# A change to a kernel

A Trainium2 kernel in raw Bass. Each change is traced through the code before it is run; then its result is given, and at the end why.

## The inputs

From the reference program:

~~~python
kernel_name = 'mk_flamingo_gated_d1_seqx_r8_808dc8'
~~~

The reference program's inputs, by name, type and shape:

~~~text
x: float32 [2, 512, 128]
ctx_1024: float32 [2, 32, 128]
g_xattn: float32 [1]
g_ffn: float32 [1]
L0_xattn_Wq: float32 [128, 128]
L0_xattn_bq: float32 [128]
L0_xattn_Wk: float32 [128, 128]
L0_xattn_bk: float32 [128]
L0_xattn_Wv: float32 [128, 128]
L0_xattn_bv: float32 [128]
L0_xattn_Wo: float32 [128, 128]
L0_ffn_Wg: float32 [8, 128]
L0_ffn_W1: float32 [8, 128, 512]
L0_ffn_b1: float32 [8, 512]
L0_ffn_W2: float32 [8, 512, 128]
L0_ffn_b2: float32 [8, 128]
~~~

## The kernel

This version passes the check below. Parts that the changes do not touch are left out, as marked.

~~~python
from contextlib import ExitStack
import concourse.bass as bass
from concourse import mybir
ALU = mybir.AluOpType
ACT = mybir.ActivationFunctionType
AX = mybir.AxisListType
F32 = mybir.dt.float32
F16 = mybir.dt.float16
I32 = mybir.dt.int32
U32 = mybir.dt.uint32
BF16 = mybir.dt.bfloat16
LN_EPS = 1e-5
# ... lines 13 to 16 left out
W_SCALE = 256.0
H_SCALE = 16.0
B2_SCALE = 256.0
def gated_block(nc, x, ctx_in, g_xattn, g_ffn, Wq, bq, Wk, bk, Wv, bv, Wo, Wg, W1, b1, W2, b2, out):
    B, N, D = x.shape
    M = ctx_in.shape[1]
    H = 16
    HD = D // H
    E, _, I = W1.shape
    P = 128
    T = N // P
    G = H * M // P
    HG = H // G
    C = I // P
    VC = HG * HD + HG
# ... lines 32 to 47 stand in the diff
        def sem(name):
            return stack.enter_context(nc.semaphore(name))
        bank = [stack.enter_context(nc.psum_tensor(f"bank{i}", [P, 512], F32)) for i in range(8)]
        ones = sb("ones", [P, P], F32)
# ... lines 52 to 56 left out
        neg_sel = sb("neg_sel", [MAX_ROWS, G, HG, M], BF16)
        expert_no = sb("expert_no", [P, E], F32)
        ident_h = sb("ident_h", [P, P], F16)
# ... lines 60 to 69 stand in the diff
        wvo_sb = sb("wvo_sb", [P, 2, D], F32)
# ... lines 71 to 77 left out
        wvT, woT, smallT = turned[:, 0:D], turned[:, D:2 * D], turned[:, C_SMALL:C_SMALL + R_ALL]
# ... lines 79 to 84 left out
        half_gate = sb("half_gate", [P, 2], F32)
# ... lines 86 to 108 left out
        p_hi = sb("p_hi", [P, B, G, N], F16)
        p_lo = sb("p_lo", [P, B, G, N], F16)
        r_den = sb("r_den", [P, B, T, G, HG], F32)
        o32 = xln
        o_hi = sb("o_hi", [P, B, N], F16)
        o_lo = sb("o_lo", [P, B, N], F16)
# ... lines 115 to 171 stand in the diff
            sem(n) for n in ("ident_done", "head_mask_done", "sel33_done", "ones33_done", "warm_done",
# ... lines 173 to 189 left out
        pv_ps, o_done, oT_ps, o_hi_done, o_lo_done, attn_ps = (
            sem(n) for n in ("pv_ps", "o_done", "oT_ps", "o_hi_done", "o_lo_done", "attn_ps"))
        zln_done, zT_ps, zT_done, rows_done = (sem(n) for n in ("zln_done", "zT_ps", "zT_done", "rows_done"))
# ... lines 193 to 205 stand in the diff
        tok = x.rearrange("b (p t) d -> p b t d", t=T)
# ... lines 207 to 222 left out
        route_bank = bank[6]
# ... lines 224 to 234 stand in the diff
        @block.sync
        def _(sp):
            sp.dma_start(wk_sb[:, :], Wk).then_inc(ld_wk, 16)
# ... lines 238 to 249 left out
            for e in range(E):
                sp.dma_start(raw1[:, e, :], W1[e]).then_inc(ld_w[e], 16)
                sp.dma_start(raw2[:, e, :].rearrange("p (c d) -> p c d", c=C),
                             W2[e].rearrange("(c p) d -> p c d", p=P)).then_inc(ld_w[e], 16)
            sp.wait_ge(b2_cleared, 1)
# ... lines 255 to 294 stand in the diff
                tiles = slice(half * T // 2, (half + 1) * T // 2)
                sp.wait_ge(out_done, half + 2)
                sp.dma_start(out_tok[:, 1, tiles], out_sb[:, 1, tiles]).then_inc(stored, 16)
            sp.wait_ge(stored, 16 * 3)
        @block.gpsimd
        def _(pool):
# ... lines 301 to 327 left out
            gp.affine_select(out=neg_sel[:, :, :, :], in_=neg_sel[:, :, :, :], pattern=[[-HG, G], [-1, HG], [0, M]],
                             compare_op=ALU.not_equal, fill=-1.0, base=0, channel_multiplier=1).then_inc(pool_step, 1)
            gp.affine_select(out=group_mask[:, :, :], in_=group_mask[:, :, :], pattern=[[0, G], [-M, HG]],
                             compare_op=ALU.is_ge, fill=0.0, base=0, channel_multiplier=1).then_inc(pool_step, 1)
            rstd_of(0)
# ... lines 333 to 339 stand in the diff
                             channel_multiplier=1).then_inc(neg_sel_done, 1)
            gp.affine_select(out=group_mask[:, :, :], in_=group_mask[:, :, :], pattern=[[0, G], [M, HG]],
# ... lines 342 to 347 stand in the diff
                    raw, hi, lo = ((raw1, W1_HI, W1_LO), (raw2, W2_HI, W2_LO))[n]
                    pool.wait_ge(w_hi_act, 2 * e + n + 1)
                    gp.tensor_scalar(raw[:, e, :], raw[:, e, :], W_SCALE, 0.0, ALU.mult, ALU.add).then_inc(w_step, 1)
# ... lines 351 to 357 stand in the diff
            v_ = v32[:, :, :].rearrange("p b (h d) -> p b h d", h=H)
            gp.tensor_tensor(v_, v_, group_mask[:, :, :].rearrange("p g h -> p (g h)").unsqueeze(1).unsqueeze(3)
                             .to_broadcast(heads), ALU.mult).then_inc(v_step, 1)
# ... lines 361 to 363 left out
            gp.tensor_tensor(v_hi, v_, unit[:, :].rearrange("p (u c) -> p u c", c=HG * HD),
                             ALU.mult).then_inc(v_step, 1)
# ... lines 366 to 425 stand in the diff
            act.dma_start(ctx_sb[:, :], ctx_in.rearrange("b m d -> (b m) d")).then_inc(ld_ctx, 16)
            def halves_high(dst, b, ready, done):
                for half, cols in enumerate(HALVES):
# ... lines 429 to 432 left out
            def weights_high(e, *which):
                act.wait_ge(ld_w[e], 32)
                for n in which or range(2):
                    raw, hi = ((raw1, W1_HI), (raw2, W2_HI))[n]
                    ac.activation(wall_e[:, e, hi:hi + I], raw[:, e, :], ACT.Copy, scale=W_SCALE).then_inc(w_hi_act, 1)
# ... lines 438 to 455 left out
            def o_high(b):
                halves_high(o_hi, b, oT_ps, o_hi_done)
            def z_whole(b):
                for half, cols in enumerate(HALVES):
                    act.wait_ge(zT_ps, 2 * b + half + 1)
                    ac.copy(zT[:, b, cols], half_bank[half][:, 0:N // 2]).then_inc(zT_done, 1)
# ... lines 462 to 470 stand in the diff
                        turn_bank[m % 2][:, 0:k * P].bitcast(F16)).then_inc(turn_done, 1)
            def gelus(n):
# ... lines 473 to 485 stand in the diff
            ac.copy(wkT[:, :], wkT_bank).then_inc(wkT_done, 1)
            act.wait_ge(ctxT_ps, 1)
            ac.copy(ctxT[:, :], ctxT_bank).then_inc(ctxT_done, 1)
# ... lines 489 to 519 left out
            p_high(0, 3)
# ... lines 521 to 527 stand in the diff
            act.wait_ge(bias_col_done, 2)
            for g in range(G):
# ... lines 530 to 559 stand in the diff
            def product(out_, a_hi, a_lo, b_hi, b_lo, start=True, stop=True):
                te.matmul(out_, a_hi, b_hi, start=start, stop=False, skip_group_check=True)
                te.matmul(out_, a_hi, b_lo, start=False, stop=False, skip_group_check=True)
# ... lines 563 to 653 left out
            def attention_out(b):
                for half in range(2):
                    pe.wait_ge(o_hi_done, 2 * b + half + 1)
                    pe.wait_ge(o_lo_done, 2 * b + half + 1)
                    for u in range(2):
                        rows = slice((2 * half + u) * P, (2 * half + u + 1) * P)
# ... lines 660 to 662 left out
            def router(b):
# ... lines 664 to 681 stand in the diff
                                       pick[:, b, t, k, :].unsqueeze(1).to_broadcast([P, T - t, E]), start=False,
# ... lines 683 to 717 stand in the diff
                    t_ = product(up_bank[n % 3][:, cols], w[:, W1_HI + c * P:W1_HI + (c + 1) * P],
# ... lines 719 to 731 stand in the diff
                pe.wait_ge(lo_done, n + 1)
                for c in range(C):
# ... lines 734 to 807 left out
                less_maxima(1, g)
# ... lines 809 to 833 stand in the diff
            count = [0]
            def link(ins):
                count[0] += 1
                ins.then_inc(dve_step, 1)
                dve.wait_ge(dve_step, count[0])
# ... lines 839 to 883 left out
            def b2_low():
                dve.wait_ge(b2_hi_done, 1)
                at = wall_e[32:33, :, B2_AT:B2_AT + D]
                ve.scalar_tensor_tensor(out=at, in0=b2_sb[32:33, :, :], scalar=B2_SCALE, in1=at, op0=ALU.mult,
                                        op1=ALU.subtract).then_inc(b2_done, 1)
            def gate_constants():
                dve.wait_ge(tanh_done, 1)
                ve.tensor_scalar(half_gate[:, 0:1], tanh_g[:, 1:2], 0.5 / (H_SCALE * W_SCALE), None, ALU.mult)
                link(ve.tensor_scalar(half_gate[:, 1:2], tanh_g[:, 1:2], -0.5 / (H_SCALE * W_SCALE), None, ALU.mult))
            def p_low(b, g):
                if (b, g) in P_HI_DVE:
                    dve.wait_ge(exp_done, b * G + g + 1)
                    ve.tensor_copy(p_hi[:, b, g, :], p32[:, b, g, :]).then_inc(p_hi_dve, 1)
                    dve.wait_ge(p_hi_dve, P_HI_DVE.index((b, g)) + 1)
                else:
                    dve.wait_ge(p_hi_done, b * G + g + 1 - sum(at < (b, g) for at in P_HI_DVE))
                ve.tensor_tensor(p_lo[:, b, g, :], p32[:, b, g, :], p_hi[:, b, g, :],
                                 ALU.subtract).then_inc(p_lo_done, 1)
# ... lines 902 to 916 left out
            def residual(b):
                for half in range(2):
                    tiles = slice(2 * half, 2 * half + 2)
                    dve.wait_ge(attn_ps, 2 * b + half + 1)
                    link(ve.scalar_tensor_tensor(
                        out=x1[:, b, tiles].rearrange("p t d -> p (t d)"), in0=half_bank[half][:, 0:N // 2],
                        scalar=1.0 / (O_SCALE * WO_SCALE), in1=x_sb[:, b, tiles].rearrange("p t d -> p (t d)"),
                        op0=ALU.mult, op1=ALU.add))
                    i_ = stats_of(x1, b, 2 * half, 2 * half + 1)
# ... lines 926 to 942 stand in the diff
                wide = [P, T, K2, E]
                ve.tensor_tensor(pick[:, b, 0:T, :, :],
                                 expert_no[:, :].unsqueeze(1).unsqueeze(1).to_broadcast(wide),
                                 top8_at[:, b, :, 0:K2].unsqueeze(3).to_broadcast(wide),
                                 ALU.is_equal).then_inc(pick_done, 1)
                ve.tensor_tensor(gap[:, b, :], top8[:, b, :, 0], top8[:, b, :, 1], ALU.subtract).then_inc(gap_done, 1)
            def locate(b):
                dve.wait_ge(pick_done, b + 1)
# ... lines 951 to 982 stand in the diff
                    dve.wait_ge(down_ps, n - 2)
# ... lines 984 to 986 left out
                ve.scalar_tensor_tensor(out=h_lo[:, k, :, :], in0=h32[k][:, :, :], scalar=H_SCALE,
                                        in1=h_hi[:, k, :, :], op0=ALU.mult, op1=ALU.subtract).then_inc(lo_done, 1)
# ... lines 989 to 1013 stand in the diff
# ... lines 1014 to 1048 left out
            maxima(1, 3)
# ... lines 1050 to 1085 stand in the diff
    import numpy as np
# ... lines 1087 to 1093 left out
        args.append(nc.dram_tensor(name, a.shape, mybir.dt.from_np(a.dtype), kind="ExternalInput").ap())
# ... lines 1095 to 1098 left out
~~~

## The check

Each version is built for the chip and then run in the instruction-level simulator with its race detector on. The run must end, and the outputs must be finite and agree with the reference within bounds. A version can fail by a data race, a semaphore race, a deadlock, NaN or inf, wrong values, a read of memory that it has not written, or a refusal by the build. The simulator fills memory that was never written with NaN and refuses most reads of bytes that still belong to an earlier tile.

## Change 1, to the kernel above

~~~diff
--- before.py
+++ after.py
@@ -32,16 +32,22 @@
     BIAS_ROWS = 33
     MAX_ROWS = 32 + H
     K2 = 2
-    SPARE = (N * K2 - E) // P
+    SPARE = (B * N * K2 - E) // P
     NB = E + SPARE
-    NBLK = B * NB
+    RING = 7
+    CAP = B * N
+    CHUNKS = CAP // P
+    RW = D + 2
+    ID_AT, GATE_AT = D, D + 1
+    ON_DVE = (4, 5, 6, 7)
+    ON_POOL = (0, 1, 2, 3)
     W1_HI, W1_LO, W2_HI, W2_LO, B2_AT, B1_AT = 0, I, 2 * I, 3 * I, 4 * I, 4 * I + D
     WR = B1_AT + 2 * C
     B2_ROWS = 33
     assert (B, N, D, M, E, I) == (2, 512, 128, 32, 8, 512)
     R_WG, R_B1, R_ALL = 0, E, E + E * C
     C_SMALL = 2 * D
-    assert NB * P >= N * K2 and SPARE == 7
+    assert NB * P >= B * N * K2 and SPARE == 15 and CHUNKS == 8
     with ExitStack() as stack:
         def sb(name, shape, dt):
             return stack.enter_context(nc.sbuf_tensor(name, shape, dt))
@@ -60,10 +66,10 @@
         before = sb("before", [P, P], F16)
         ones_h = sb("ones_h", [P, P], F16)
         b2_rows = sb("b2_rows", [P, P], F16)
-        fills = sb("fills", [P, E, 4], F32)
-        spare_of = sb("spare_of", [P, E, E, 4], F32)
-        spare_end = sb("spare_end", [1, SPARE, E - 1], F32)
-        zeros = sb("zeros", [P, 2 * D], F16)
+        fills = sb("fills", [1, E, CHUNKS - 1], F32)
+        below = sb("below", [1, E, E], F32)
+        spare_no = sb("spare_no", [1, SPARE, E - 1], F32)
+        spare_next = sb("spare_next", [1, SPARE], F32)
         x_sb = sb("x_sb", [P, B, T, D], F32)
         ctx_sb = sb("ctx_sb", [B * M, D], F32)
         wk_sb = sb("wk_sb", [P, D], F32)
@@ -115,57 +121,58 @@
         x1 = sb("x1", [P, B, T, D], F32)
         zln = xln
         zT = k_bd[:, :, :, :].rearrange("p b h m -> p b (h m)")
-        rows = sb("rows", [P, B, T, 2 * D], F16)
+        rows = sb("rows", [P, B, T, K2, RW], U32)
+        rows_h, rows_f, rows_i = (rows[:, :, :, :, :].bitcast(dt) for dt in (F16, F32, I32))
         logits = sb("logits", [P, B, T, E], F32)
         top8 = sb("top8", [P, B, T, E], F32)
         top8_at = sb("top8_at", [P, B, T, E], U32)
         pick = sb("pick", [P, B, T + 1, K2, E], F16)
         gap = sb("gap", [P, B, T], F32)
         th = sb("th", [P, B, T], F32)
-        w_1 = sb("w_1", [P, B, T], F32)
-        w_2 = sb("w_2", [P, B, T], F32)
-        fuller = sb("fuller", [P, E, 4], F32)
-        spare_cnt = sb("spare_cnt", [P, E, E, 4], F32)
-        spare_at = sb("spare_at", [P, B, E], F32)
-        moved = sb("moved", [P, T, E], F32)
-        place = sb("place", [P, T, E], F32)
         picked = sb("picked", [P, T, K2, E], F32)
         inside = sb("inside", [P, T, K2], F32)
         slot = sb("slot", [P, B, T, K2], U32)
-        ends = sb("ends", [1, SPARE, E - 1], F32)
-        spare_n = sb("spare_n", [1, SPARE], F32)
-        spare_e = sb("spare_e", [1, B, SPARE], I32)
+        fuller = sb("fuller", [1, E, CHUNKS - 1], F32)
+        spares = sb("spares", [1, E], F32)
+        spares_below = sb("spares_below", [1, E, E], F32)
+        spare_first = sb("spare_first", [1, E], F32)
+        reached = sb("reached", [1, SPARE, E - 1], F32)
+        spare_expert = sb("spare_expert", [1, SPARE], F32)
+        spare_base = sb("spare_base", [1, SPARE], F32)
+        spare_chunk = sb("spare_chunk", [1, SPARE], F32)
+        spare_v = sb("spare_v", [1, SPARE], I32)
         raw1 = sb("raw1", [P, E, I], F32)
         raw2 = sb("raw2", [P, E, C * D], F32)
         wall = sb("wall", [P, E * WR // 2], U32)
-        spare_raw = sb("spare_raw", [P, SPARE * WR // 2], U32)
+        spare_raw = sb("spare_raw", [P, RING * WR // 2], U32)
         wall_e = wall[:, :].bitcast(F16).rearrange("p (e w) -> p e w", e=E)
-        spare_w = spare_raw[:, :].bitcast(F16).rearrange("p (j w) -> p j w", j=SPARE)
+        spare_w = spare_raw[:, :].bitcast(F16).rearrange("p (j w) -> p j w", j=RING)
         unit = sb("unit", [P, B * D], F32)
-        z_rows = sb("z_rows", [P, B, NB, 2 * D], F16)
-        zTb = raw1[:, :, :].rearrange("p e i -> p (e i)").bitcast(F16)[:, 0:NBLK * 2 * P].rearrange(
-            "p (n h t) -> p n h t", n=NBLK, h=2)
+        z_rows = sb("z_rows", [P, NB, RW], U32)
+        z_h, z_f = (z_rows[:, :, :].bitcast(dt) for dt in (F16, F32))
+        zTb = raw1[:, :, :].rearrange("p e i -> p (e i)").bitcast(F16)[:, 0:NB * 2 * P].rearrange(
+            "p (n h t) -> p n h t", n=NB, h=2)
         h32 = [p32[:, 0, i, :].rearrange("p (c t) -> p c t", c=C) for i in range(3)]
         h_hl = p32[:, 1, 0:3, :].rearrange("p g n -> p (g n)").bitcast(F16).rearrange(
             "p (h i c t) -> p h i c t", h=2, i=3, c=C)
         h_hi, h_lo = h_hl[:, 0], h_hl[:, 1]
-        taken = [p_hi[:, b].rearrange("p g n -> p (g n)").bitcast(F32).rearrange("p (t k d) -> p t k d", t=T, k=K2)
+        taken = [p_hi[:, b].rearrange("p g n -> p (g n)").bitcast(F32).rearrange("p (k t d) -> p k t d", t=T, k=K2)
                  for b in range(B)]
-        o_blk = raw2[:, :, :].rearrange("p e i -> p (e i)")[:, 0:NBLK * D].rearrange("p (n d) -> p n d", n=NBLK)
-        half_y = p_lo[:, 0, 0:2].rearrange("p g n -> p (g n)").bitcast(F32).rearrange("p (t d) -> p t d", t=T)
+        o_blk = raw2[:, :, :].rearrange("p e i -> p (e i)")[:, 0:NB * D].rearrange("p (n d) -> p n d", n=NB)
+        half_y = [p_lo[:, b, 0:2].rearrange("p g n -> p (g n)").bitcast(F32) for b in range(B)]
         out_sb = xln
         warm = p_hi[:, 1, 0, :]
-        sent = [nc.dram_tensor(f"sent{b}", [NB * P, 2 * D], F16).ap() for b in range(B)]
-        made = [nc.dram_tensor(f"made{b}", [NB * P, D], F32).ap() for b in range(B)]
+        sent = nc.dram_tensor("sent", [E * CAP, RW], U32).ap()
+        made = nc.dram_tensor("made", [P + K2 * CAP, D], F32).ap()
         ld_x = [sem(f"ld_x{b}") for b in range(B)]
         ld_ctx, ld_wk, ld_wvo, ld_small, ld_wq, ld_bk, ld_bq, ld_bv, ld_g, ld_b2 = (
             sem(n) for n in ("ld_ctx", "ld_wk", "ld_wvo", "ld_small", "ld_wq", "ld_bk", "ld_bq", "ld_bv", "ld_g",
                              "ld_b2"))
         ld_w = [sem(f"ld_w{e}") for e in range(E)]
         stored = sem("stored")
-        pool_step, w_step, max_consts, neg_sel_done, group_mask_done, route_consts, zeros_done, b2_cleared = (
+        pool_step, w_step, max_consts, neg_sel_done, group_mask_done, route_consts, b2_cleared = (
             sem(n) for n in ("pool_step", "w_step", "max_consts", "neg_sel_done", "group_mask_done", "route_consts",
-                             "zeros_done", "b2_cleared"))
+                             "b2_cleared"))
         wkT_ps, ctxT_ps, bq33_ps, turned_ps, kT_ps, v_ps, g_ps = (
             sem(n) for n in ("wkT_ps", "ctxT_ps", "bq33_ps", "turned_ps", "kT_ps", "v_ps", "g_ps"))
         ident_done, head_mask_done, sel33_done, ones33_done, warm_done, cleared_early = (
@@ -193,13 +200,14 @@
         logits_ps, pick_done, gap_done, th_done, rank_ps, slot_done, spare_done = (
             sem(n) for n in ("logits_ps", "pick_done", "gap_done", "th_done", "rank_ps", "slot_done", "spare_done"))
         b2_hi_done, b2_done, b1_done = sem("b2_hi_done"), sem("b2_done"), sem("b1_done")
-        cleared = [sem(f"cleared{b}") for b in range(B)]
+        cleared, zeros_done, rows_twice, weighed = (
+            sem(n) for n in ("cleared", "zeros_done", "rows_twice", "weighed"))
         scattered = [sem(f"scattered{b}") for b in range(B)]
-        z_loaded = [[sem(f"z_loaded{b}_{i}") for i in range(3)] for b in range(B)]
-        spare_loaded = [sem(f"spare_loaded{j}") for j in range(SPARE)]
-        kept = [sem(f"kept{b}") for b in range(B)]
-        gathered = [[sem(f"gathered{b}_{t}") for t in range(T)] for b in range(B)]
-        w_hi_act, w_split = sem("w_hi_act"), sem("w_split")
+        z_got = [sem(f"z_got{m}") for m in range((NB + 1) // 2)]
+        spare_loaded = [sem(f"spare_loaded{j}") for j in range(RING)]
+        put = sem("put")
+        back = [[sem(f"back{b}_{k}") for k in range(K2)] for b in range(B)]
+        w_hi_act, w_split, w_split_dve = sem("w_hi_act"), sem("w_split"), sem("w_split_dve")
         turn_ps, turn_done, up_ps, gelu_done, hi_done, lo_done, down_ps, o_kept = (
             sem(n) for n in ("turn_ps", "turn_done", "up_ps", "gelu_done", "hi_done", "lo_done", "down_ps", "o_kept"))
         out_done = sem("out_done")
@@ -224,11 +232,7 @@
         up_bank = [bank[2], bank[3], bank[7]]
         turn_bank = [bank[4], bank[0]]
         down_bank = [bank[5], bank[1]]
-        Z_LOADS = [(0, 4), (4, 8), (8, NB)]
-        STORES = [(0, 4), (4, 8), (8, 12), (12, NB)]
-        TURNS = []
-        for b in range(B):
-            TURNS += [tuple(range(b * NB + j, b * NB + min(j + 2, NB))) for j in range(0, NB, 2)]
+        TURNS = [tuple(range(j, min(j + 2, NB))) for j in range(0, NB, 2)]
         P_HI_DVE = [(0, 0), (0, 2)]
         HALVES = [slice(0, N // 2), slice(N // 2, N)]
         block = stack.enter_context(nc.Block())
@@ -255,40 +259,37 @@
             for r in (0, 32):
                 sp.dma_start(b2_sb[r:r + 1, :, :], b2.rearrange("(a e) d -> a e d", a=1)).then_inc(ld_b2, 16)
             sp.wait_ge(zeros_done, 1)
-            for b in range(B):
-                sp.dma_start(sent[b].rearrange("(j p) c -> p j c", p=P),
-                             zeros[:, :].unsqueeze(1).to_broadcast([P, NB, 2 * D])).then_inc(cleared[b], 16)
-            def load_rows(b):
-                sp.wait_ge(scattered[b], 16 * T * K2)
-                for i, (j0, j1) in enumerate(Z_LOADS):
-                    sp.dma_start(z_rows[:, b, j0:j1, :],
-                                 sent[b][j0 * P:j1 * P, :].rearrange("(j p) c -> p j c", p=P)).then_inc(
-                                     z_loaded[b][i], 16)
-            def load_spare(b):
-                sp.wait_ge(spare_done, b + 1)
-                if b == 0:
-                    sp.wait_ge(w_split, 2 * E)
+            sp.dma_start(sent.rearrange("(p j r) c -> p j (r c)", p=P, r=4),
+                         z_rows[:, 0:4, :].rearrange("p r c -> p (r c)").unsqueeze(1).to_broadcast(
+                             [P, E * CAP // (4 * P), 4 * RW])).then_inc(cleared, 16)
+            def spare(j):
+                sp.wait_ge(spare_done, 1)
+                return sp.value_load(spare_v[0:1, j:j + 1], min_val=0, max_val=E * CHUNKS - 1)
+            def load_spare(j, v):
+                if j == 0:
                     sp.wait_ge(b2_done, 1)
                     sp.wait_ge(b1_done, 1)
-                for j in range(SPARE):
-                    e = sp.value_load(spare_e[0:1, b, j:j + 1], min_val=0, max_val=E - 1)
-                    if b:
-                        sp.wait_ge(down_ps, (b - 1) * NB + E + j + 1)
-                    sp.dma_start(spare_raw[:, j * WR // 2:(j + 1) * WR // 2],
-                                 wall[:, bass.ds(e * (WR // 2), WR // 2)]).then_inc(spare_loaded[j], 16)
-            def keep(b, *which):
-                for i in which:
-                    j0, j1 = STORES[i]
-                    sp.wait_ge(o_kept, b * NB + j1)
-                    sp.dma_start(made[b][j0 * P:j1 * P, :].rearrange("(j p) d -> p j d", p=P),
-                                 o_blk[:, b * NB + j0:b * NB + j1, :]).then_inc(kept[b], 16)
-            load_rows(0)
-            load_spare(0)
-            keep(0, 0, 1)
-            load_rows(1)
-            keep(0, 2, 3)
-            load_spare(1)
-            keep(1, 0, 1, 2, 3)
+                    sp.wait_ge(w_split, 2 * len(ON_POOL))
+                    sp.wait_ge(w_split_dve, 2 * len(ON_DVE))
+                if j >= RING:
+                    sp.wait_ge(down_ps, E + j - RING + 1)
+                sp.dma_start(spare_raw[:, (j % RING) * WR // 2:(j % RING + 1) * WR // 2],
+                             wall[:, bass.ds((v // CHUNKS) * (WR // 2), WR // 2)]).then_inc(spare_loaded[j % RING], 16)
+            def spare_rows(j, v):
+                sp.dma_start(z_rows[:, E + j, :], sent[bass.ds(v * P, P), :]).then_inc(z_got[(E + j) // 2], 16)
+            for b in range(B):
+                sp.wait_ge(scattered[b], 16 * T * K2)
+            for m in range(E // 2):
+                sp.dma_start(z_rows[:, 2 * m:2 * m + 2, :],
+                             sent.rearrange("(e r) c -> r e c", e=E)[0:P, 2 * m:2 * m + 2, :]).then_inc(z_got[m], 16)
+            for j in range(SPARE):
+                v = spare(j)
+                spare_rows(j, v)
+                load_spare(j, v)
+            sp.wait_ge(put, 16 * NB)
+            for k in range(K2):
+                sp.dma_start(taken[0][:, k], made[1 + k * CAP:1 + k * CAP + N, :].rearrange("(p t) d -> p t d", t=T)
+                             ).then_inc(back[0][k], 16)
             sp.wait_ge(out_done, 1)
             sp.dma_start(out_tok[:, 0], out_sb[:, 0]).then_inc(stored, 16)
             for half in range(2):
@@ -333,7 +334,6 @@
             pool.wait_ge(xln_done, 2)
             gp.memset(unit[:, :], 1.0).then_inc(pool_step, 1)
             gp.memset(b2_sb[:, :, :], 0.0).then_inc(b2_cleared, 1)
-            gp.memset(zeros[:, :], 0.0).then_inc(zeros_done, 1)
             pool.wait_ge(pool_step, 8)
             gp.affine_select(out=neg_sel[:, :, :, :], in_=neg_sel[:, :, :, :], pattern=[[-HG, G], [-1, HG], [0, M]],
                              compare_op=ALU.not_equal, fill=-1.0, base=-32,
@@ -342,6 +342,33 @@
                              compare_op=ALU.is_ge, fill=0.0, base=M - 1,
                              channel_multiplier=-1).then_inc(group_mask_done, 1)
             rstd_of(1)
+            gp.iota(rows_i[:, :, :, :, ID_AT], [[N, B], [1, T], [CAP, K2]], base=1, channel_multiplier=T,
+                    allow_small_or_imprecise_dtypes=True).then_inc(route_consts, 1)
+            gp.iota(spare_no[:, :, :], [[1, SPARE], [0, E - 1]], base=0, channel_multiplier=0,
+                    allow_small_or_imprecise_dtypes=True).then_inc(route_consts, 1)
+            gp.iota(spare_next[:, :], [[1, SPARE]], base=1, channel_multiplier=0,
+                    allow_small_or_imprecise_dtypes=True).then_inc(route_consts, 1)
+            pool.wait_ge(pool_step, 9)
+            gp.affine_select(out=ident_h[:, :], in_=ones[:, :], pattern=[[-1, P]], compare_op=ALU.is_equal, fill=0.0,
+                             base=0, channel_multiplier=1).then_inc(route_consts, 1)
+            gp.affine_select(out=before[:, :], in_=ones[:, :], pattern=[[1, P]], compare_op=ALU.is_gt, fill=0.0,
+                             base=0, channel_multiplier=-1).then_inc(route_consts, 1)
+            gp.memset(ones_h[:, :], 1.0).then_inc(route_consts, 1)
+            gp.memset(pick[:, :, :, :, :], 0.0).then_inc(route_consts, 1)
+            gp.iota(expert_no[:, :], [[1, E]], base=0, channel_multiplier=0,
+                    allow_small_or_imprecise_dtypes=True).then_inc(route_consts, 1)
+            gp.iota(fills[:, :, :], [[0, E], [P, CHUNKS - 1]], base=P, channel_multiplier=0,
+                    allow_small_or_imprecise_dtypes=True).then_inc(route_consts, 1)
+            gp.memset(below[:, :, :], 1.0).then_inc(pool_step, 1)
+            gp.memset(b2_rows[:, :], 0.0).then_inc(pool_step, 1)
+            gp.memset(wall_e[:, :, B2_AT:B2_AT + D], 0.0).then_inc(route_consts, 1)
+            pool.wait_ge(pool_step, 11)
+            pool.wait_ge(route_consts, 10)
+            for r in (0, 32):
+                gp.memset(b2_rows[r:r + 1, :], H_SCALE * W_SCALE / B2_SCALE).then_inc(route_consts, 1)
+            pool.wait_ge(route_consts, 12)
+            gp.affine_select(out=below[:, :, :], in_=below[:, :, :], pattern=[[1, E], [-1, E]],
+                             compare_op=ALU.is_gt, fill=0.0, base=0, channel_multiplier=0).then_inc(route_consts, 1)
             def split_weights(e, *which):
                 pool.wait_ge(ld_w[e], 32)
                 for n in which or range(2):
@@ -351,7 +378,6 @@
                     pool.wait_ge(w_step, 2 * e + n + 1)
                     gp.tensor_tensor(wall_e[:, e, lo:lo + I], raw[:, e, :], wall_e[:, e, hi:hi + I],
                                      ALU.subtract).then_inc(w_split, 1)
-            split_weights(0, 0)
             heads = [P, B, H, HD]
             pool.wait_ge(group_mask_done, 1)
             pool.wait_ge(v32_done, 1)
@@ -366,60 +392,31 @@
             pool.wait_ge(v_step, 2)
             gp.tensor_tensor(v_lo[:, :, :, :].rearrange("p b g c -> p (b g) c"), v_, v_hi,
                              ALU.subtract).then_inc(v_done, 1)
-            pool.wait_ge(pool_step, 9)
-            gp.affine_select(out=ident_h[:, :], in_=ones[:, :], pattern=[[-1, P]], compare_op=ALU.is_equal, fill=0.0,
-                             base=0, channel_multiplier=1).then_inc(route_consts, 1)
-            gp.affine_select(out=before[:, :], in_=ones[:, :], pattern=[[1, P]], compare_op=ALU.is_gt, fill=0.0,
-                             base=0, channel_multiplier=-1).then_inc(route_consts, 1)
-            gp.memset(ones_h[:, :], 1.0).then_inc(route_consts, 1)
-            gp.memset(pick[:, :, :, :, :], 0.0).then_inc(route_consts, 1)
-            gp.iota(expert_no[:, :], [[1, E]], base=0, channel_multiplier=0,
-                    allow_small_or_imprecise_dtypes=True).then_inc(route_consts, 1)
-            gp.iota(spare_end[:, :, :], [[P, SPARE], [-P, E - 1]], base=P * (E - 2), channel_multiplier=0,
-                    allow_small_or_imprecise_dtypes=True).then_inc(route_consts, 1)
-            for k in range(4):
-                gp.memset(fills[:, :, k], P * (k + 1.0) if k < 3 else -1.0).then_inc(route_consts, 1)
-            gp.memset(spare_of[:, :, :, :], float(P)).then_inc(pool_step, 1)
-            gp.memset(b2_rows[:, :], 0.0).then_inc(pool_step, 1)
-            gp.memset(wall_e[:, :, B2_AT:B2_AT + D], 0.0).then_inc(route_consts, 1)
-            pool.wait_ge(pool_step, 11)
-            pool.wait_ge(route_consts, 11)
-            for r in (0, 32):
-                gp.memset(b2_rows[r:r + 1, :], H_SCALE * W_SCALE / B2_SCALE).then_inc(route_consts, 1)
-            pool.wait_ge(route_consts, 13)
-            gp.affine_select(out=spare_of[:, :, :, :], in_=spare_of[:, :, :, :], pattern=[[1, E], [-1, E], [0, 4]],
-                             compare_op=ALU.is_gt, fill=0.0, base=0, channel_multiplier=0).then_inc(pool_step, 1)
-            pool.wait_ge(pool_step, 12)
-            gp.iota(spare_of[:, :, :, 3], [[-P // E, E], [0, E]], base=P * (E - 1) // E, channel_multiplier=0,
-                    allow_small_or_imprecise_dtypes=True).then_inc(route_consts, 1)
-            split_weights(0, 1)
+            split_weights(0)
             split_weights(1)
             pool.wait_ge(p_lo_done, G)
             split_weights(2)
+            split_weights(3)
             rstd_of(2)
-            for e in range(3, E):
-                split_weights(e)
-            def scatter(b):
-                pool.wait_ge(cleared[b], 16)
+            def scatter(b, *tiles):
+                pool.wait_ge(cleared, 16)
                 pool.wait_ge(rows_done, b + 1)
+                pool.wait_ge(rows_twice, b + 1)
                 pool.wait_ge(slot_done, b + 1)
-                for t in range(T):
+                pool.wait_ge(weighed, b + 1)
+                for t in tiles:
                     for k in range(K2):
                         gp.indirect_dma_start(
-                            sent[b], bass.IndirectOffsetOnAxis(ap=slot[:, b, t, k:k + 1], axis=0),
-                            rows[:, b, t, :], None).then_inc(scattered[b], 16)
-            def gather(b):
-                pool.wait_ge(kept[b], 16 * len(STORES))
-                for t in range(T):
-                    for k in range(K2):
-                        gp.indirect_dma_start(
-                            taken[b][:, t, k, :], None, made[b],
-                            bass.IndirectOffsetOnAxis(ap=slot[:, b, t, k:k + 1], axis=0)).then_inc(gathered[b][t], 16)
-            scatter(0)
+                            sent, bass.IndirectOffsetOnAxis(ap=slot[:, b, t, k:k + 1], axis=0),
+                            rows[:, b, t, k, :], None).then_inc(scattered[b], 16)
+            scatter(0, 0)
             rstd_of(3)
-            scatter(1)
-            gather(0)
-            gather(1)
+            scatter(0, 1, 2, 3)
+            scatter(1, 0, 1, 2, 3)
+            for n in range(NB):
+                pool.wait_ge(o_kept, n + 1)
+                gp.indirect_dma_start(made, bass.IndirectOffsetOnAxis(ap=z_rows[:, n, ID_AT:ID_AT + 1], axis=0),
+                                      o_blk[:, n, :], None).then_inc(put, 16)
         @block.scalar
         def _(act):
             ac = nc.scalar
@@ -462,9 +459,13 @@
             def router_tanh(b):
                 act.wait_ge(gap_done, b + 1)
                 ac.activation(th[:, b, :], gap[:, b, :], ACT.Tanh, scale=0.5).then_inc(th_done, 1)
+            def rows_again(b):
+                act.wait_ge(rows_done, b + 1)
+                ac.copy(rows_h[:, b, :, 1, 0:2 * D], rows_h[:, b, :, 0, 0:2 * D]).then_inc(rows_twice, 1)
             def keep_turned(m):
                 if m == 0:
-                    act.wait_ge(w_split, 2 * E)
+                    act.wait_ge(w_split, 2 * len(ON_POOL))
+                    act.wait_ge(w_split_dve, 2 * len(ON_DVE))
                 act.wait_ge(turn_ps, m + 1)
                 n, k = TURNS[m][0], len(TURNS[m])
                 ac.copy(zTb[:, n:n + k, :, :].rearrange("p n h t -> p (n h t)"),
@@ -473,13 +474,13 @@
                 act.wait_ge(up_ps, n + 1)
                 if n >= 3:
                     act.wait_ge(lo_done, n - 2)
-                b, j = divmod(n, NB)
                 for c in range(C):
-                    if j < E:
-                        bias = smallT[:, R_B1 + j * C + c:R_B1 + j * C + c + 1]
+                    if n < E:
+                        bias = smallT[:, R_B1 + n * C + c:R_B1 + n * C + c + 1]
                     else:
-                        bias = spare_w[:, j - E, B1_AT + 2 * c:B1_AT + 2 * c + 2].bitcast(F32)
-                        act.wait_ge(spare_loaded[j - E], 16 * (b + 1))
+                        turn_no, at = divmod(n - E, RING)
+                        bias = spare_w[:, at, B1_AT + 2 * c:B1_AT + 2 * c + 2].bitcast(F32)
+                        act.wait_ge(spare_loaded[at], 16 * (turn_no + 1))
                     ac.activation(h32[n % 3][:, c, :], up_bank[n % 3][:, c * P:(c + 1) * P], ACT.Gelu, bias=bias,
                                   scale=1.0 / W_SCALE).then_inc(gelu_done, 1)
             act.wait_ge(wkT_ps, 1)
@@ -521,7 +522,8 @@
             weights_high(2)
             ac.copy(wall_e[:, :, B1_AT:B1_AT + 2 * C].bitcast(F32),
                     smallT[:, R_B1:R_B1 + E * C].rearrange("p (e c) -> p e c", e=E)).then_inc(b1_done, 1)
-            weights_high(3)
+            for e in range(3, E):
+                weights_high(e)
             bias_columns(1)
             o_high(0)
             max_rows(1)
@@ -530,30 +532,33 @@
                 exponentials(1, g)
                 if g < 1:
                     p_high(1, g)
-            z_whole(0)
-            for e in (4, 5, 6, 7):
-                weights_high(e)
             for g in range(1, G):
                 p_high(1, g)
+            z_whole(0)
             act.wait_ge(ld_b2, 32)
-            act.wait_ge(route_consts, 11)
+            act.wait_ge(route_consts, 10)
             ac.activation(wall_e[0:B2_ROWS, :, B2_AT:B2_AT + D], b2_sb[:, :, :], ACT.Copy,
                           scale=B2_SCALE).then_inc(b2_hi_done, 1)
             router_tanh(0)
+            o_high(1)
+            rows_again(0)
+            z_whole(1)
+            rows_again(1)
+            router_tanh(1)
             ac.activation(gelu_first[:, :], ones[:, 0:1], ACT.Gelu)
-            o_high(1)
-            z_whole(1)
             keep_turned(0)
             gelus(0)
             keep_turned(1)
             gelus(1)
-            for n in range(2, NBLK):
+            for n in range(2, NB):
                 gelus(n)
-                if n == 4:
-                    router_tanh(1)
                 for m, blocks in enumerate(TURNS):
                     if m >= 2 and blocks[0] == n + 2:
                         keep_turned(m)
+            act.wait_ge(put, 16 * NB)
+            for k in range(K2):
+                act.dma_start(taken[1][:, k], made[1 + k * CAP + N:1 + (k + 1) * CAP, :].rearrange(
+                    "(p t) d -> p t d", t=T)).then_inc(back[1][k], 16)
         @block.tensor
         def _(pe):
             te = nc.tensor
@@ -664,18 +669,23 @@
                 pe.wait_ge(zT_done, 2 * (b + 1))
                 if b:
                     pe.wait_ge(slot_done, b)
-                    pe.wait_ge(spare_done, b)
                 for t in range(T):
                     t_ = te.matmul(route_bank[:, (b * T + t) * E:(b * T + t + 1) * E], zT[:, b, t * P:(t + 1) * P],
                                    smallT[:, R_WG:R_WG + E], start=True, stop=True)
                 t_.then_inc(logits_ps, 1)
             def ranks(b):
-                pe.wait_ge(route_consts, 14)
+                pe.wait_ge(route_consts, 13)
                 pe.wait_ge(pick_done, b + 1)
                 at = B * T * E + b * (T + 1) * E
+                for before_b in range(b):
+                    for t in range(T):
+                        for k in range(K2):
+                            te.matmul(route_bank[:, at:at + (T + 1) * E], ones_h[:, :],
+                                      pick[:, before_b, t, k, :].unsqueeze(1).to_broadcast([P, T + 1, E]),
+                                      start=(t == 0 and k == 0 and before_b == 0), stop=False, skip_group_check=True)
                 for k in range(K2):
-                    te.matmul(route_bank[:, at:at + (T + 1) * E], before[:, :], pick[:, b, :, k, :], start=(k == 0),
-                              stop=False, skip_group_check=True)
+                    te.matmul(route_bank[:, at:at + (T + 1) * E], before[:, :], pick[:, b, :, k, :],
+                              start=(b == 0 and k == 0), stop=False, skip_group_check=True)
                 for t in range(T):
                     for k in range(K2):
                         t_ = te.matmul(route_bank[:, at + (t + 1) * E:at + (T + 1) * E], ones_h[:, :],
@@ -683,35 +693,26 @@
                                        stop=(t == T - 1 and k == K2 - 1), skip_group_check=True)
                 t_.then_inc(rank_ps, 1)
             def turn(m):
-                b = TURNS[m][0] // NB
                 if m >= 2:
                     pe.wait_ge(turn_done, m - 1)
                 elif m == 1:
                     pe.wait_ge(zT_done, 2 * B)
+                pe.wait_ge(z_got[m], 16 if TURNS[m][0] < E else 16 * len(TURNS[m]))
                 for i, n in enumerate(TURNS[m]):
-                    j = n - b * NB
-                    for load, (j0, j1) in enumerate(Z_LOADS):
-                        if j0 == j or (i == 0 and j0 <= j < j1):
-                            pe.wait_ge(z_loaded[b][load], 16)
                     for h in range(2):
                         at = (2 * i + h) * P // 2
                         t_ = te.transpose(turn_bank[m % 2][:, at:at + P // 2].bitcast(F16),
-                                          z_rows[:, b, j, h * D:(h + 1) * D], ident_h[:, :])
+                                          z_h[:, n, h * D:(h + 1) * D], ident_h[:, :])
                 t_.then_inc(turn_ps, 1)
             def weights_of(n):
-                j = n % NB
-                return wall_e[:, j, :] if j < E else spare_w[:, j - E, :]
+                return wall_e[:, n, :] if n < E else spare_w[:, (n - E) % RING, :]
             def up(n):
-                b, j = divmod(n, NB)
-                m = [i for i, blocks in enumerate(TURNS) if n in blocks][0]
-                pe.wait_ge(turn_done, m + 1)
+                pe.wait_ge(turn_done, n // 2 + 1)
                 if n >= 3:
                     pe.wait_ge(gelu_done, C * (n - 2))
-                if j < E:
-                    if b == 0:
-                        pe.wait_ge(w_split, 2 * j + 1)
-                else:
-                    pe.wait_ge(spare_loaded[j - E], 16 * (b + 1))
+                if n >= E:
+                    turn_no, at = divmod(n - E, RING)
+                    pe.wait_ge(spare_loaded[at], 16 * (turn_no + 1))
                 w = weights_of(n)
                 for c in range(C):
                     cols = slice(c * P, (c + 1) * P)
@@ -719,13 +720,10 @@
                                  w[:, W1_LO + c * P:W1_LO + (c + 1) * P], zTb[:, n, 0, :], zTb[:, n, 1, :])
                 t_.then_inc(up_ps, 1)
             def down(n):
-                b, j = divmod(n, NB)
                 if n >= 2:
                     pe.wait_ge(o_kept, n - 1)
                 if n == 0:
                     pe.wait_ge(b2_done, 1)
-                if b == 0 and j < E:
-                    pe.wait_ge(w_split, 2 * j + 2)
                 w = weights_of(n)
                 out_ = down_bank[n % 2][:, 0:D]
                 te.matmul(out_, b2_rows[:, :], w[:, B2_AT:B2_AT + D], start=True, stop=False, skip_group_check=True)
@@ -809,25 +807,24 @@
             scores_transposed(1, 2, 3)
             transpose_halves(0, zln, zln_done, zT_ps)
             router(0)
+            values(1)
             ranks(0)
-            values(1)
             transpose_halves(1, o32, o_done, oT_ps)
             attention_out(1)
             transpose_halves(1, zln, zln_done, zT_ps)
+            router(1)
+            ranks(1)
             turn(0)
             up(0)
             turn(1)
             up(1)
-            router(1)
-            for n in range(NBLK):
+            for n in range(NB):
                 for m, blocks in enumerate(TURNS):
                     if m >= 2 and blocks[0] == n + 3:
                         turn(m)
-                if n + 2 < NBLK:
+                if n + 2 < NB:
                     up(n + 2)
                 down(n)
-                if n == 2:
-                    ranks(1)
         @block.vector
         def _(dve):
             ve = nc.vector
@@ -926,17 +923,18 @@
                 moments_of(b, i_)
             def split_rows(b):
                 dve.wait_ge(zln_done, 2 * (b + 1))
-                link(ve.tensor_copy(rows[:, b, :, 0:D], zln[:, b]))
-                ve.tensor_tensor(rows[:, b, :, D:2 * D], zln[:, b], rows[:, b, :, 0:D],
+                link(ve.tensor_copy(rows_h[:, b, :, 0, 0:D], zln[:, b]))
+                ve.tensor_tensor(rows_h[:, b, :, 0, D:2 * D], zln[:, b], rows_h[:, b, :, 0, 0:D],
                                  ALU.subtract).then_inc(rows_done, 1)
-            def choose(b):
-                dve.wait_ge(route_consts, 14)
+            def read_logits(b):
+                dve.wait_ge(route_consts, 13)
                 dve.wait_ge(logits_ps, b + 1)
                 at = b * T * E
                 link(ve.tensor_copy(logits[:, b].rearrange("p t e -> p (t e)"), route_bank[:, at:at + T * E]))
                 for t in range(T):
                     i_ = ve.max(top8[:, b, t, :], logits[:, b, t, :])
                 link(i_)
+            def choose(b):
                 for t in range(T):
                     i_ = ve.max_index(top8_at[:, b, t, :], top8[:, b, t, :], logits[:, b, t, :])
                 link(i_)
@@ -951,32 +949,41 @@
                 dve.wait_ge(rank_ps, b + 1)
                 at = B * T * E + b * (T + 1) * E
                 rank = route_bank[:, at:at + T * E].rearrange("p (t e) -> p t e", t=T)
-                total = route_bank[:, at + T * E:at + (T + 1) * E]
-                link(ve.tensor_tensor(fuller[:, :, :], total.unsqueeze(2).to_broadcast([P, E, 4]), fills[:, :, :],
-                                      ALU.is_gt))
-                link(ve.tensor_tensor(spare_cnt[:, :, :, :].rearrange("p e f k -> p e (f k)"),
-                                      fuller[:, :, :].rearrange("p e k -> p (e k)").unsqueeze(1).to_broadcast(
-                                          [P, E, E * 4]),
-                                      spare_of[:, :, :, :].rearrange("p e f k -> p e (f k)"), ALU.mult))
-                link(ve.tensor_reduce(spare_at[:, b, :], spare_cnt[:, :, :, :].rearrange("p e f k -> p e (f k)"),
-                                      AX.X, ALU.add))
-                link(ve.scalar_tensor_tensor(out=moved[:, :, :], in0=rank, scalar=float(P),
-                                             in1=spare_at[:, b, :].unsqueeze(1).to_broadcast([P, T, E]),
-                                             op0=ALU.is_ge, op1=ALU.mult))
-                link(ve.tensor_tensor(place[:, :, :], moved[:, :, :], rank, ALU.add))
                 link(ve.tensor_tensor(picked[:, :, :, :], pick[:, b, 0:T, :, :],
-                                      place[:, :, :].unsqueeze(2).to_broadcast([P, T, K2, E]), ALU.mult))
+                                      rank.unsqueeze(2).to_broadcast([P, T, K2, E]), ALU.mult))
                 link(ve.tensor_reduce(inside[:, :, :], picked[:, :, :, :], AX.X, ALU.add))
-                ve.scalar_tensor_tensor(out=slot[:, b], in0=top8_at[:, b, :, 0:K2], scalar=float(P),
+                ve.scalar_tensor_tensor(out=slot[:, b], in0=top8_at[:, b, :, 0:K2], scalar=float(CAP),
                                         in1=inside[:, :, :], op0=ALU.mult, op1=ALU.add).then_inc(slot_done, 1)
-                link(ve.tensor_tensor(ends[:, :, :], spare_at[0:1, b, 1:E].unsqueeze(1).to_broadcast(
-                    [1, SPARE, E - 1]), spare_end[:, :, :], ALU.is_le))
-                link(ve.tensor_reduce(spare_n[:, :], ends[:, :, :], AX.X, ALU.add))
-                ve.tensor_copy(spare_e[:, b, :], spare_n[:, :]).then_inc(spare_done, 1)
             def weigh(b):
                 dve.wait_ge(th_done, b + 1)
-                ve.tensor_scalar(w_1[:, b, :], th[:, b, :], 1.0, half_gate[:, 0:1], ALU.add, ALU.mult)
-                link(ve.tensor_scalar(w_2[:, b, :], th[:, b, :], -1.0, half_gate[:, 1:2], ALU.add, ALU.mult))
+                ve.tensor_scalar(rows_f[:, b, :, 0, GATE_AT], th[:, b, :], 1.0, half_gate[:, 0:1], ALU.add, ALU.mult)
+                ve.tensor_scalar(rows_f[:, b, :, 1, GATE_AT], th[:, b, :], -1.0, half_gate[:, 1:2], ALU.add,
+                                 ALU.mult).then_inc(weighed, 1)
+            def list_spares():
+                at = B * T * E + (B - 1) * (T + 1) * E
+                total = route_bank[0:1, at + T * E:at + (T + 1) * E]
+                link(ve.tensor_tensor(fuller[:, :, :], total.unsqueeze(2).to_broadcast([1, E, CHUNKS - 1]),
+                                      fills[:, :, :], ALU.is_gt))
+                link(ve.tensor_reduce(spares[:, :], fuller[:, :, :], AX.X, ALU.add))
+                link(ve.tensor_tensor(spares_below[:, :, :], spares[:, :].unsqueeze(1).to_broadcast([1, E, E]),
+                                      below[:, :, :], ALU.mult))
+                link(ve.tensor_reduce(spare_first[:, :], spares_below[:, :, :], AX.X, ALU.add))
+                first = spare_first[:, 1:E].unsqueeze(1).to_broadcast([1, SPARE, E - 1])
+                link(ve.tensor_tensor(reached[:, :, :], first, spare_no[:, :, :], ALU.is_le))
+                link(ve.tensor_reduce(spare_expert[:, :], reached[:, :, :], AX.X, ALU.add))
+                link(ve.tensor_tensor(reached[:, :, :], reached[:, :, :], first, ALU.mult))
+                link(ve.tensor_reduce(spare_base[:, :], reached[:, :, :], AX.X, ALU.max))
+                link(ve.tensor_tensor(spare_chunk[:, :], spare_next[:, :], spare_base[:, :], ALU.subtract))
+                link(ve.tensor_scalar(spare_chunk[:, :], spare_chunk[:, :], CHUNKS - 1.0, None, ALU.min))
+                ve.scalar_tensor_tensor(out=spare_v[:, :], in0=spare_expert[:, :], scalar=float(CHUNKS),
+                                        in1=spare_chunk[:, :], op0=ALU.mult, op1=ALU.add).then_inc(spare_done, 1)
+            def split_weights(e):
+                for n in range(2):
+                    raw, hi, lo = ((raw1, W1_HI, W1_LO), (raw2, W2_HI, W2_LO))[n]
+                    dve.wait_ge(w_hi_act, 2 * e + n + 1)
+                    ve.scalar_tensor_tensor(out=wall_e[:, e, lo:lo + I], in0=raw[:, e, :], scalar=W_SCALE,
+                                            in1=wall_e[:, e, hi:hi + I], op0=ALU.mult,
+                                            op1=ALU.subtract).then_inc(w_split_dve, 1)
             def split_hidden(n):
                 dve.wait_ge(gelu_done, C * (n + 1))
                 if n >= 3:
@@ -989,25 +996,22 @@
             def keep_out(n):
                 dve.wait_ge(down_ps, n + 1)
                 if n == 0:
-                    dve.wait_ge(w_split, 2 * E)
-                ve.tensor_copy(o_blk[:, n, :], down_bank[n % 2][:, 0:D]).then_inc(o_kept, 1)
-            def finish(b):
-                halves = ((0, 1), (2, 3))
-                for tiles in halves:
-                    for t in tiles:
-                        dve.wait_ge(gathered[b][t], 16 * K2)
-                        i_ = ve.scalar_tensor_tensor(out=half_y[:, t, :], in0=taken[b][:, t, 0, :],
-                                                     scalar=w_1[:, b, t:t + 1], in1=x1[:, b, t, :], op0=ALU.mult,
-                                                     op1=ALU.add)
-                    link(i_)
-                    for t in tiles:
-                        i_ = ve.scalar_tensor_tensor(out=out_sb[:, b, t, :], in0=taken[b][:, t, 1, :],
-                                                     scalar=w_2[:, b, t:t + 1], in1=half_y[:, t, :], op0=ALU.mult,
-                                                     op1=ALU.add)
-                    if b or tiles == halves[1]:
-                        i_.then_inc(out_done, 1)
+                    dve.wait_ge(w_split, 2 * len(ON_POOL))
+                    dve.wait_ge(w_split_dve, 2 * len(ON_DVE))
+                ve.tensor_scalar(o_blk[:, n, :], down_bank[n % 2][:, 0:D], z_f[:, n, GATE_AT:GATE_AT + 1], None,
+                                 ALU.mult).then_inc(o_kept, 1)
+            def finish(b, *parts):
+                dve.wait_ge(back[b][0], 16)
+                link(ve.tensor_tensor(half_y[b], taken[b][:, 0].rearrange("p t d -> p (t d)"),
+                                      x1[:, b].rearrange("p t d -> p (t d)"), ALU.add))
+                dve.wait_ge(back[b][1], 16)
+                for t0, t1 in parts:
+                    ve.tensor_tensor(out_sb[:, b, t0:t1].rearrange("p t d -> p (t d)"),
+                                     taken[b][:, 1, t0:t1].rearrange("p t d -> p (t d)"),
+                                     half_y[b][:, t0 * D:t1 * D], ALU.add).then_inc(out_done, 1)
             ve.memset(warm, 0.5).then_inc(warm_done, 1)
             ve.memset(neg_sel[:, :, :, :], 0.0).then_inc(cleared_early, 1)
+            ve.memset(z_f[:, 0:4, :], 0.0).then_inc(zeros_done, 1)
             dve.wait_ge(ld_x[0], 16)
             moments_of(0, stats_of(x_sb, 0, *range(T)))
             dve.wait_ge(kT_ps, 1)
@@ -1050,36 +1054,35 @@
             split_maxima(1)
             residual(0)
             normalise(zln, x1, 0, B + 1, zln_done)
-            split_rows(0)
-            p_low(1, 0)
+            for g in range(G):
+                p_low(1, g)
+            read_logits(0)
             choose(0)
-            locate(0)
-            p_low(1, 1)
-            p_low(1, 2)
-            p_low(1, 3)
-            gate_constants()
-            b2_low()
-            weigh(0)
             normalise_heads(1, 0)
             normalise_heads(1, 1)
+            split_rows(0)
+            gate_constants()
             o_low(1)
+            locate(0)
+            weigh(0)
             residual(1)
             normalise(zln, x1, 1, B + 2, zln_done)
             split_rows(1)
-            for n in range(NBLK):
+            read_logits(1)
+            choose(1)
+            locate(1)
+            weigh(1)
+            list_spares()
+            for e in ON_DVE:
+                split_weights(e)
+            b2_low()
+            for n in range(NB):
                 split_hidden(n)
-                if n == 1:
-                    choose(1)
-                if n == 3:
-                    locate(1)
-                if n == 5:
-                    weigh(1)
-                if n == NB + 10:
-                    finish(0)
                 if n:
                     keep_out(n - 1)
-            keep_out(NBLK - 1)
-            finish(1)
+            keep_out(NB - 1)
+            finish(0, (0, T))
+            finish(1, (0, T // 2), (T // 2, T))
 INS = ["x", "ctx_1024", "g_xattn", "g_ffn", "L0_xattn_Wq", "L0_xattn_bq", "L0_xattn_Wk", "L0_xattn_bk", "L0_xattn_Wv",
        "L0_xattn_bv", "L0_xattn_Wo", "L0_ffn_Wg", "L0_ffn_W1", "L0_ffn_b1", "L0_ffn_W2", "L0_ffn_b2"]
 def kernel(**inputs):
~~~

### Trace

1. Inventory, in diff order.
   - Constants: SPARE over both batches, NB, RING=7, CAP, CHUNKS, RW, ID_AT, GATE_AT, ON_DVE/ON_POOL.
   - Buffers: `fills`, `below`, `spare_no` and `spare_next` are new or reshaped. `rows` and `z_rows` become U32 with an id and a gate word. `sent` and `made` are now one tensor each. `zTb`, `o_blk`, `taken` and `half_y` are re-cut.
   - Semaphores: `cleared`, `zeros_done`, `rows_twice`, `weighed`, `z_got`, `put`, `back`, `w_split_dve`.
   - SP: one clear, row loads, spare loop, return loads. Pool: constants earlier, half of the weight splits, scatters both ways.
   - ACT: `rows_again`, new order, return DMAs. PE: ranks over both batches, order, fewer waits. DVE: `list_spares`, `split_weights`, gate in `keep_out`, `finish`.

2. Sizes. SPARE = (2048-8)//128 = 15, NB = 23, CAP = 1024, CHUNKS = 8. `rows` grows from 4096 to 2·4·2·130·4 = 8320 bytes, while `z_rows` shrinks from 15360 to 11960. `spare_of`, `spare_cnt`, `zeros`, `moved` and `place` disappear, so total SBUF falls. `zTb` and `o_blk` each need 23·512 = 11776 bytes of the 16384 in raw1 and raw2. `taken[b]` needs 4096 bytes of p_hi[:, b], which has exactly 4·512·2 = 4096. `half_y[b]` needs 2048 and has 2048.

3. Pool counts. The first three iotas give `route_consts` 3. Then ident_h, before, ones_h, pick, expert_no and fills give 9, and the wall memset gives 10. Two b2_rows memsets give 12 and `below` gives 13. The waits use 10, 12 and 13. `pool_step` goes 9, 10, 11, and `pool.wait_ge(pool_step, 11)` precedes the in-place select on `below`. The counts agree.

4. Clear of `sent`. DVE does `ve.memset(z_f[:, 0:4, :], 0.0)` and SP waits `zeros_done`. The view "(p j r) c" has 128·16·4 = 8192 rows, all covered. Could SP overwrite z_rows while the clear still reads it? Pool waits `cleared` 16 before any scatter, and SP waits both `scattered[b]` at 128 before loading z_rows. That chain orders it.

5. Ids and slots. The iota gives 1 + 512b + t + 4p + 1024k. The return reads `made[1 + k * CAP:...]` as (p t), with batch 1 at +N. These match, and the maximum is 2048 in 2176 rows. A slot is expert·1024 + rank, with rank at most 1023 because a token picks an expert once.

6. Ranks. For b=1 the first ones_h matmul has start=True and covers all (T+1)·E = 40 columns, and `before` then has start=False. The PSUM page says start clears written bits over the bank, not data. The batch 0 group is closed by then: `router(1)` waits `slot_done` 1, after the DVE read. The last group of columns receives both batches' totals, since pick[:, :, T] is zero.

7. Spare list. `fuller` counts total > 128(k+1), which gives ceil(total/128)-1. `below` keeps i>j, so spare_first[e] sums lower experts. `reached` counts experts with first <= j; its masked maximum is that expert's first, or 0 for expert 0. Chunk = j+1-first, clamped to 7. Sum of spares is at most 15. Unused j give expert 7 and a chunk past its fill, which holds zeros. If expert 7 really filled chunk 7, repeated rows carry equal results. v is at most 63, so v·P+P is at most 8192.

8. Is every record complete before its scatter? The z words of k=0 come from DVE (`rows_done`), those of k=1 from ACT `rows_again` (`rows_twice`). Gates come from DVE (`weighed`), and ids from Pool's iota, covered by Pool's own wait on `route_consts`. `half_gate` is complete by the link in `gate_constants`, before weigh(0). Scatter waits on all of them.

9. PE lost its `w_split` waits in `up` and `down`. Does anything replace them? `up(0)` waits `turn_done` 1, and keep_turned(0) waits `w_split` 8 and `w_split_dve` 8 first. Pool handles e=0..3 in order, so w_step matches 2e+n+1; DVE handles e=4..7 for 8 increments. The same waits protect the raw1 alias; keep_out(0) repeats them for raw2.

10. z_got. Main m=0..3 get 16 each. Spare j goes to (8+j)//2: j=0,1 to 4, and j=14 alone to 11. PE waits 32 for pairs and 16 for TURNS[11]=(22,).

11. The ring. j=7 waits down_ps 9, so block 8, which used slot 0, is finished, its gelu bias included. Could SP stall PE? At n=13 PE turns blocks 16 and 17; spare_rows(9) follows load_spare(8), which needs down_ps 10, and 13 are done. At n=19 block 22 follows load_spare(13), needing 15. At n=20 up(22) needs load_spare(14), which waits 16. No cycle. `spare_loaded[0]` reaches 16, 32, 48 for j=0, 7, 14, each refill after the readers' waits.

12. Order across engines. DVE runs p_low(1), read_logits(0), choose(0), heads(1). PE runs router(0), values(1), ranks(0), transposes(1). ACT runs z_whole(0), b2, router_tanh(0), o_high(1), rows_again(0). DVE reaches split_rows(0) before o_low(1), so rows_again(0) is fed after o_high(1). Pool's scatter(0, 0) needs weighed 1, which precedes residual(1); rstd_of(3) follows it, as DVE's second normalise into zln needs. For batch 1, z_whole(1), rows_again(1) and router_tanh(1) match split_rows(1), read_logits(1) and choose(1). This does not deadlock.

13. Output. `keep_out` multiplies PSUM by a [P,1] fp32 SBUF scalar, legal on VectorE. The z_f read follows z_got through PE's turn and down_ps. Pool waits o_kept n+1, then scatters o_blk by id. Readers wait `put` at 16·23 = 368, the full count, so shared increments do no harm. out_done reaches 1, 2, 3, matching SP.

14. Empty slots have id 0. Every put containing padding therefore writes `made` row 0, repeatedly inside one DMA and across DMAs, with no wait between. The DMA page says same-queue DMAs are unordered and duplicated indices keep one writer. Does a reader see it? All return reads begin at row 1 or later, and each padding value is 0 times a finite output. The values are safe. As accesses they do overlap; whether the detector reports indirect writes of one Pool queue against each other is not printed.

15. Runtime expressions: `v // CHUNKS` on a loaded register divides by 8. Whether the builder lowers it is not shown; its range stays 0..7.

16. Weighing. Routing, counts, aliases and waits all close. The riskiest new access is the indirect put into `made`. For the rows that matter, `sp.wait_ge(put, 16 * NB)` and its ACT twin close it; padding on row 0 remains the residual danger of a reported race, followed by a build refusal of the division. The forecast is a pass.

Verdict before the run: it passes the check (chance of passing: 73 in 100).

### Result

The version failed with a data race.

~~~text
RaceCondition: Single-core race (core 0)
WRITE(made) without proper synchronization with prior op WRITE(made) that updates put to 96, but this WRITE only waited on put >= 0. Both are SDMA packets (numbered per (queue, engine) ring, over the whole run, in the order their producers registered them): prior is packets on SWDGE queue 0 (qPoolDynamic) engines 9,10,11,12,13,14,15 (#21 on engine 0); current is packet #23 on SWDGE queue 0 (qPoolDynamic) engine 15: one is a single packet on engine 15 and the other is sprayed over several engines, of which that one is not known to move, alone, the bytes both touch, so no ring position is credit [cut]
Prior Instruction I-693 :  PL DMACopy out=[dt.float32@made_set:[[128, 2176], [1, 128]]] in=[dt.float32@raw2_set+640:[[4096, 128], [1, 128]], dt.uint32@z_rows_set+778:[[2990, 128], [1, 1]], R[Pool_last_index_691]] queue=qPoolDynamic mode=Copy oob_is_err=True cce_op=AluOpType.bypass single_packet=False ant_dge_precooked=False  update:S[put]+=16
Current Instruction I-701 :  PL DMACopy out=[dt.float32@made_set:[[128, 2176], [1, 128]]] in=[dt.float32@raw2_set+896:[[4096, 128], [1, 128]], dt.uint32@z_rows_set+1038:[[2990, 128], [1, 1]], R[Pool_last_index_699]] queue=qPoolDynamic mode=Copy oob_is_err=True cce_op=AluOpType.bypass single_packet=False ant_dge_precooked=False  update:S[put]+=16
~~~

## Trying a fix

Step 14 names this overlap on row 0 of `made`. I-693 is the put of n=5 (o_blk offset 640, put to 96); I-701 is n=7 (offset 896) and waited on put >= 0. Each put must wait for all earlier ones. The message is cut after "credit".

~~~diff
--- before.py
+++ after.py
@@ -416,4 +416,5 @@
             for n in range(NB):
                 pool.wait_ge(o_kept, n + 1)
+                pool.wait_ge(put, 16 * n)
                 gp.indirect_dma_start(made, bass.IndirectOffsetOnAxis(ap=z_rows[:, n, ID_AT:ID_AT + 1], axis=0),
                                       o_blk[:, n, :], None).then_inc(put, 16)
~~~

Before put n, Pool has issued exactly n puts of 16, so the full count 16 * n proves that all earlier writes landed. Row 0 is then never written by two puts at once. The readers still wait 368, and no earlier work waits for a put, so no cycle arises. Repeats of row 0 inside one put remain, though no reader uses that row. A report on those, or a later fault in the spare blocks, is the main risk. Chance of passing: 84 in 100.

The patched version passed the check.

The run confirms that ordering the puts removes the reported race; the patched version was not run on a chip. Which puts carry padding is known only when the kernel runs, and any two of them may, so with one shared row 0 each put has to wait for all earlier ones; this gives up the overlap between puts. Row 0 is also not the only row that two puts can share. If expert 7 fills its chunk 7, the spare blocks clamped to chunk 7 put its real rows again, as step 7 notes; the wait orders these writes too, while separate discard rows for the padding would not. Repeats of row 0 within one put remain: no wait can order them, and they are harmless here because all of them write the same bytes and no reader uses that row.

## Why change 1 failed

Two DMA writes of the same bytes need an order between them, such as a semaphore wait, whether or not the bytes are read later. The message names the puts of n=5 and n=7 but not the row. These are the first blocks of two different experts, and the id of a real record is unique, so id 0 is all that they can share. The Trainium skill's page on DMA bandwidth and descriptors says that a shared engine or queue does not order them. Before the change, `keep` stored disjoint row ranges of `made[b]` directly, so no two stores met.

On a chip the result should be unharmed (not run): every return read starts at `made[1 + ...]`, so row 0 is never consumed.

The trace in hindsight. Step 14 reached the exact collision and let it go: it closed on the values being safe and on the detector's treatment of one queue being unprinted. The check fails a version for a data race between two unordered writes, and the rule on queues was cited in that same step. The 23 blocks put 2944 rows for 2048 records, so at least 896 rows are padding or repeats of a clamped block. That is more than the 128 rows of one block, so an overlap between puts was certain.

Step 16 then said that the waits all close, which is false for the puts among themselves, and ranked this as residual danger beside the division, which built. Step 13's remark that shared increments do no harm holds for the readers' full count; it says nothing of the writers among themselves. The sizes of step 2 (8320, 11960) and the ring waits of step 11 (10, 15 and 16) hold.

To carry over. When a change turns plain stores into indirect scatters, trace the index that padding rows carry. If several DMAs in flight send padding to one row, count it as a data race even when that row is never read.
